# A change to a kernel

A Trainium2 kernel in raw Bass. Each change is traced through the code before it is run; then its result is given, and at the end why.

## The inputs

From the reference program:

~~~python
kernel_name = 'mk_adaln_ffn_d2_seqx_r4_35e4f6'
~~~

The reference program's inputs, by name, type and shape:

~~~text
x: float32 [8, 256, 1024]
itok_B_1_14: int32 [8]
itok_B_1_7: int32 [8]
L0_cond_weight: float32 [16, 1024, 1024]
L0_ffn_gamma: float32 [1024]
L0_ffn_beta: float32 [1024]
L0_ffn_w1: float32 [1024, 1024]
L0_ffn_b1: float32 [1024]
L0_ffn_w3: float32 [1024, 1024]
L0_ffn_b3: float32 [1024]
L1_cond_weight: float32 [1024, 1024]
L1_cond_bias: float32 [1024]
L1_cond_lora_a_weights: float32 [8, 16, 1024]
L1_cond_lora_b_weights: float32 [8, 1024, 16]
L1_cond_scaling_factors: float32 [8]
L1_ffn_W_res: float32 [16, 1024]
L1_ffn_W_pre: float32 [4, 1024]
L1_ffn_W_post: float32 [4, 1024]
L1_ffn_H_res_base: float32 [4, 4]
L1_ffn_H_pre_base: float32 [4]
L1_ffn_H_post_base: float32 [4]
L1_ffn_gate: float32 [1]
L1_ffn_W_branch: float32 [256, 256]
~~~

## The kernel

This version passes the check below. Parts that the changes do not touch are left out, as marked.

~~~python
from contextlib import ExitStack
import concourse.bass as bass
from concourse import mybir
F32 = mybir.dt.float32
F32R = mybir.dt.float32r
BF16 = mybir.dt.bfloat16
I32 = mybir.dt.int32
ALU = mybir.AluOpType
ACT = mybir.ActivationFunctionType
AX = mybir.AxisListType
P = 128
LN_EPS = 1e-5
# ... lines 13 to 18 left out
def adaln_ffn(nc, x_tok, x_tr, cond_w, ids_cond, ids_lora, gamma, beta, w1, b1, w3, b3, base_w, base_w_nat,
              lora_a, lora_bt, lora_b_nat, bias_row, bias_col, scaling, head_w, head_base, gate, branch_w, out):
    NB, _, NTOK, D = x_tok.shape
    KC = D // P
    PAIRS = KC // 2
    S = NTOK * P
# ... lines 25 to 36 left out
    HALF = NB // 2
# ... lines 38 to 44 left out
    def wait(eng, sem, n):
        if isinstance(n, int) and n <= 0:
            return
        eng.wait_ge(sem, n)
    with ExitStack() as ctx:
# ... lines 50 to 62 left out
        def sem(name):
            return ctx.enter_context(nc.semaphore(name))
        PS = ctx.enter_context(nc.psum_tensor("PS", [P, 8, H2], F32))
        T_BANK, O_BANK, LL_BANK, LG_BANK = 4, 6, 6, 7
# ... lines 67 to 69 left out
        xT_hi = sb("xT_hi", [P, KC, S], F32R)
        xT_lo = sb("xT_lo", [P, KC, S], F32R)
# ... lines 72 to 79 left out
        gate_c = sb("gate_c", [P, 4], F32)
# ... lines 81 to 87 left out
        vecs = sa("vecs", [P, 6, D], F32)
# ... lines 89 to 115 left out
        sq = sb("sq", [P, D], F32)
        xr = [sb(f"xr{t}", [P, D], F32) for t in range(NTOK)]
# ... lines 118 to 130 left out
        my = [sb(f"my{i}", [P, D], F32)[:, :] for i in range(MIX)]
        mr = [sb(f"mr{i}", [P, D], F32) for i in range(MIX)]
        dg = [sb(f"dg{i}", [P, NR, P], F32) for i in range(2)]
        rest.close()
        part_w.close()
        ny = [sb_in(ctx, f"ny{i}", [P, D], F32) for i in range(GROUP)]
        nr = [sb_in(ctx, f"nr{i}", [P, D], F32) for i in range(GROUP)]
        hflat = [h[:, :, :, :].rearrange("p t i j -> p (t i j)") for h in hres]
        vec_ld, ids_ld, ones_set = sem("vec_ld"), sem("ids_ld"), sem("ones_set")
        id_zero, id_set = sem("id_zero"), sem("id_set")
        misc_ld, wb_split, b_set, b_ld = sem("misc_ld"), sem("wb_split"), sem("b_set"), sem("b_ld")
        st_ld = [sem(f"st_ld{i}") for i in range(ST)]
        st_max, st_inv, st_q, st_T, st_ev = sem("st_max"), sem("st_inv"), sem("st_q"), sem("st_T"), sem("st_ev")
        swst, swld = sem("swst"), sem("swld")
        v_mm, v_sb, v_T, v_hi, v_lo = sem("v_mm"), sem("v_sb"), sem("v_T"), sem("v_hi"), sem("v_lo")
        c_mm, c_sb, c_st = sem("c_mm"), sem("c_sb"), sem("c_st")
        wld = [sem(f"wld{i}") for i in range(PAIRS)]
        whi_done, wlo_done, l0_pair, l0_evac = sem("whi_done"), sem("wlo_done"), sem("l0_pair"), sem("l0_evac")
        ln_step, ln_sqrt, q1_done, q2_done = sem("ln_step"), sem("ln_sqrt"), sem("q1_done"), sem("q2_done")
        t1_done, e1_done, m1_done, o1_done = sem("t1_done"), sem("e1_done"), sem("m1_done"), sem("o1_done")
        t3_done, e3_done, m3_done, o3_done = sem("t3_done"), sem("e3_done"), sem("m3_done"), sem("o3_done")
        g_pre, g_act, g_step = sem("g_pre"), sem("g_act"), sem("g_step")
        xr_ld, xb3_done, x1_done = sem("xr_ld"), sem("xb3_done"), sem("x1_done")
        x1_st = [sem(f"x1_st{t}") for t in range(NTOK)]
        x1n_ld = [sem(f"x1n_ld{t}") for t in range(NTOK)]
        xt_done, xh_done, xl_done = sem("xt_done"), sem("xh_done"), sem("xl_done")
        a_ld, a_hi, a_lo, e_ld, e_hi, e_lo = sem("a_ld"), sem("a_hi"), sem("a_lo"), sem("e_ld"), sem("e_hi"), sem("e_lo")
        ll_done, f_done, ls_done = sem("ll_done"), sem("f_done"), sem("ls_done")
        l1_done, lg_done, y_ev, ss_done = sem("l1_done"), sem("lg_done"), sem("y_ev"), sem("ss_done")
        hd_step, hd_sqrt, hd_exp, xp_step = sem("hd_step"), sem("hd_sqrt"), sem("hd_exp"), sem("xp_step")
        xpT_done, xph_done, xpl_done, br_done = sem("xpT_done"), sem("xph_done"), sem("xpl_done"), sem("br_done")
        xrb_ld, rr_done = sem("xrb_ld"), sem("rr_done")
        y_st = [sem(f"y_st{t}") for t in range(NTOK)]
        r_st = [sem(f"r_st{t}") for t in range(NTOK)]
        sk_step, sk_exp = sem("sk_step"), sem("sk_exp")
        k_step = [sem(f"k_step{i}") for i in range(2)]
        my_ld = [sem(f"my_ld{i}") for i in range(MIX)]
        o_st = [sem(f"o_st{i}") for i in range(MIX)]
        dg_done, pm_done, pm_ev, mx_acc = sem("dg_done"), sem("pm_done"), sem("pm_ev"), sem("mx_acc")
        n_ld = [sem(f"n_ld{i}") for i in range(GROUP)]
        n_st = sem("n_st")
        b_zero = sem("b_zero")
        gate_step, gate_exp = sem("gate_step"), sem("gate_exp")
# ... lines 174 to 184 left out
        def _(sp):
            sp.dma_start(ids[0:1, 0, :], ids_cond).then_inc(ids_ld, 16)
            sp.dma_start(ids[0:1, 1, :], ids_lora).then_inc(ids_ld, 16)
            def load_w(s, pr):
                a = sp.value_load(ids[0:1, 0, bass.ds(s, 1)], min_val=0, max_val=cond_w.shape[0] - 1)
                if s == HALF:
                    sp.wait_ge(wlo_done, pr + 1)
                else:
                    wait(sp, l0_pair, (s - 1) * PAIRS + pr + 1)
                src = cond_w[bass.ds(a, 1), :, 2 * pr:2 * pr + 2, :].rearrange("a p c n -> (a p) c n")
                sp.dma_start(w_raw[pr][:, :, :], src).then_inc(wld[pr], 16)
                xs = x_tr[s:s + 1, :, 2 * pr:2 * pr + 2, :].rearrange("a p c n -> (a p) c n")
                sp.dma_start(x_raw[pr][:, :, :], xs).then_inc(wld[pr], 16)
            def load_base(pr):
                sp.wait_ge(l0_pair, (HALF - 1) * PAIRS + pr + 1)
                sp.dma_start(w_raw[pr][:, :, :], base_w[:, 2 * pr:2 * pr + 2, :]).then_inc(wld[pr], 16)
# ... lines 201 to 209 left out
            def load_scales(w, v):
                sp.wait_ge(swst, 16 * (w + 1))
                sp.dma_start(vecs[:, v, :], sw_dram[w:w + 1].rearrange("w c p -> w (c p)").to_broadcast([P, D])
                             ).then_inc(swld, 16)
            def load_xres(s):
                wait(sp, x1_done, NTOK * s)
                sp.dma_start(xres[:, :, :], x_tok[bass.ds(s, 1), :, :, :].rearrange("a p t n -> (a p) t n")).then_inc(xr_ld, 16)
            def store_x1(s, t):
                sp.wait_ge(x1_done, NTOK * s + t + 1)
                sp.dma_start(x1_dram[bass.ds(NTOK * s + t, 1), :, :].rearrange("a p n -> (a p) n"),
                             x1buf[t][:, :]).then_inc(x1_st[t], 16)
            load_stage(0)
            load_stage(1)
            sp.wait_ge(ids_ld, 32)
# ... lines 224 to 241 left out
            load_w(1, 3)
            load_xres(0)
            load_w(2, 0)
            load_nat(0)
            load_nat(1)
            load_w(2, 1)
# ... lines 248 to 250 left out
            load_w(2, 2)
# ... lines 252 to 254 left out
            load_w(2, 3)
            load_nat(6)
            load_nat(7)
            def step_a(s):
                load_w(s + 1, 0)
                load_w(s + 1, 1)
                store_x1(s - 2, 0)
                load_w(s + 1, 2)
                store_x1(s - 2, 1)
                load_w(s + 1, 3)
                load_xres(s - 1)
# ... lines 266 to 279 stand in the diff
                    step_a_base(s)
                else:
                    step_a(s)
            sp.wait_ge(c_sb, 2)
# ... lines 284 to 292 stand in the diff
                sp.dma_start(x1n[t][:, :], x1_dram[bass.ds(NTOK * b + t, 1), :, :].rearrange("a p n -> (a p) n")
                             ).then_inc(x1n_ld[t], 16)
            def load_lora(b):
                a = sp.value_load(ids[0:1, 1, bass.ds(b, 1)], min_val=0, max_val=NA - 1)
                wait(sp, a_lo, b)
                sp.dma_start(a_st[:, :, :], lora_a[bass.ds(a, 1), :, :, :].rearrange("a p c r -> (a p) c r")).then_inc(a_ld, 16)
                wait(sp, e_lo, b)
                for r in (0, 32, 64):
                    sp.dma_start(estage[r:r + RANK, 0:D], lora_bt[bass.ds(a, 1), :, :].rearrange("a r n -> (a r) n")).then_inc(e_ld, 16)
                    sp.dma_start(estage[r:r + RANK, D:D + NH], c_dram[bass.ds(a, 1), :, :].rearrange("a r n -> (a r) n")).then_inc(e_ld, 16)
                    sp.dma_start(e_scale[r:r + RANK, :], scaling[bass.ds(a, 1), :].to_broadcast([RANK, 1])).then_inc(e_ld, 16)
            def load_xr(b):
                for t in range(NTOK):
                    wait(sp, r_st[t], 16 * b)
# ... lines 307 to 318 left out
            def step_b(b, first=False, last=False):
# ... lines 320 to 322 left out
                    for t in range(NTOK):
                        load_x1n(b + 1, t)
                    load_lora(b + 1)
# ... lines 326 to 332 stand in the diff
            store_x1(NB - 2, 1)
            load_xres(NB - 1)
            for t in range(NTOK):
                load_x1n(1, t)
            sp.wait_ge(b_set, 1)
            for r in (RANK, 32 + RANK, 64 + RANK):
                sp.dma_start(estage[r:r + 1, 0:D], bias_row).then_inc(b_ld, 16)
                sp.dma_start(estage[r:r + 1, D:D + NH], cb_dram).then_inc(b_ld, 16)
            sp.dma_start(wbst[:, :, :], branch_w).then_inc(b_ld, 16)
            load_lora(0)
            store_x1(NB - 1, 0)
            store_x1(NB - 1, 1)
# ... lines 345 to 359 left out
            sp.wait_ge(wlo_done, PAIRS)
            for j in range(MIX):
                load_mix(j)
            sp.wait_ge(l1_done, 4 * NB)
# ... lines 364 to 390 left out
        def _(pool):
            nc.gpsimd.memset(ident[:, :], 0.0).then_inc(id_zero, 1)
            pool.wait_ge(id_zero, 1)
            nc.gpsimd.affine_select(out=ident[:, :], in_=ident[:, :], compare_op=ALU.not_equal, fill=1.0,
                                    base=0, pattern=[[-1, P]], channel_multiplier=1).then_inc(id_set, 1)
            def split_lo(pr):
                pool.wait_ge(whi_done, pr + 1)
                nc.gpsimd.tensor_tensor(w_lo[pr][:, :, :], w_raw[pr][:, :, :], w_hi[pr][:, :, :],
                                        ALU.subtract).then_inc(wlo_done, 1)
            def add_b3(s):
                pool.wait_ge(xr_ld, 16 * (s + 1))
                for t in range(NTOK):
                    nc.gpsimd.tensor_tensor(xres[:, t, :], xres[:, t, :], vecs[:, V_B3, :], ALU.add).then_inc(xb3_done, 1)
            pool.wait_ge(vec_ld, 16 * 4)
            for s in range(HALF - 2):
                add_b3(s)
            split_lo(0)
            split_lo(1)
            add_b3(HALF - 2)
            split_lo(2)
            split_lo(3)
            for s in range(HALF - 1, NB):
                add_b3(s)
            def lora_lo(b):
                pool.wait_ge(a_hi, b + 1)
                nc.gpsimd.tensor_tensor(av_lo[:, :, 0:RANK], a_st[:, :, :], av_hi[:, :, 0:RANK],
                                        ALU.subtract).then_inc(a_lo, 1)
# ... lines 418 to 420 left out
        def _(act):
            def split_hi(pr):
                act.wait_ge(wld[pr], 32 * HALF + 16)
                nc.scalar.activation(w_hi[pr][:, :, :], w_raw[pr][:, :, :], ACT.Copy).then_inc(whi_done, 1)
            def evac_stage(m):
                wq = (w1q, w3q)[m // KC]
                for h in range(2):
                    act.wait_ge(st_T, 2 * m + h + 1)
                    nc.scalar.activation(wq[:, 4 * h:4 * h + 4, (m % KC) * P:(m % KC + 1) * P],
                                         PS[:, T_BANK + h, :].rearrange("p (c n) -> p c n", c=4),
                                         ACT.Identity, bias=round_c[:, 1:2]).then_inc(st_ev, 1)
            def evac_l0(s, t):
                act.wait_ge(l0_pair, PAIRS * (s + 1))
                wait(act, t1_done, 4 * (s - 1) + 2 * t + 2)
                nc.scalar.activation(hbuf[t][:, :].rearrange("p (b n) -> p b n", b=2), PS[:, 2 * t:2 * t + 2, :],
                                     ACT.Copy).then_inc(l0_evac, 1)
# ... lines 437 to 440 left out
            def quant1(s, t):
                act.wait_ge(ln_step, LN_OPS * (NTOK * s + t + 1))
                nc.scalar.activation(hbuf[t][:, :], hbuf[t][:, :], ACT.Identity, bias=round_c[:, 0:1],
                                     scale=lnst[:, t, 9:10]).then_inc(q1_done, 1)
# ... lines 445 to 451 left out
            def evac_T(s, t, which):
                done, ev = (t1_done, e1_done) if which == 1 else (t3_done, e3_done)
                if which == 1:
                    wait(act, m3_done, 4 * (s - 1) + 2 * t + 2)
                else:
                    act.wait_ge(m1_done, 4 * s + 2 * t + 2)
                for h in range(2):
                    act.wait_ge(done, 4 * s + 2 * t + h + 1)
                    nc.scalar.activation(qT[t][:, 4 * h:4 * h + 4, :],
                                         PS[:, T_BANK + h, :].rearrange("p (c n) -> p c n", c=4),
                                         ACT.Identity, bias=round_c[:, 1:2]).then_inc(ev, 1)
            act.wait_ge(ones_set, 1)
            for m in range(KC):
                evac_stage(m)
                if m == 3:
                    for v, src in ((V_GAMMA, gamma), (V_BETA, beta)):
# ... lines 468 to 475 stand in the diff
                act.dma_start(vecs[:, v, :], src.to_broadcast([P, D])).then_inc(vec_ld, 16)
            ln_root(0, 0)
            evac_stage(KC)
            evac_stage(KC + 1)
            quant1(0, 0)
            evac_stage(KC + 2)
            evac_stage(KC + 3)
            ln_root(0, 1)
            evac_T(0, 0, 1)
            quant1(0, 1)
            evac_stage(KC + 4)
            evac_stage(KC + 5)
            evac_T(0, 1, 1)
            gelu(0, 0)
            quant2(0, 0)
            gelu(0, 1)
            quant2(0, 1)
            evac_l0(1, 0)
# ... lines 494 to 499 stand in the diff
            def composites_1():
                act.wait_ge(v_mm, KC)
                nc.scalar.activation(vsb[0:NH, :].rearrange("p (b n) -> p b n", b=2), PS[0:NH, O_BANK:O_BANK + 2, :],
                                     ACT.Copy).then_inc(v_sb, 1)
            def composites_2():
                act.wait_ge(c_mm, 2)
                nc.scalar.activation(csb[:, 0, :], PS[:, O_BANK, 0:NH], ACT.Copy).then_inc(c_sb, 1)
                nc.scalar.activation(csb[0:1, 1, :], PS[0:1, O_BANK, NH:2 * NH], ACT.Copy).then_inc(c_sb, 1)
                act.wait_ge(v_T, 1)
# ... lines 509 to 527 stand in the diff
                evac_T(s - 1, 1, 1)
                gelu(s - 1, 0)
                quant2(s - 1, 0)
                if s == HALF - 1:
# ... lines 532 to 549 stand in the diff
                nc.scalar.activation(av_hi[:, :, 0:RANK], a_st[:, :, :], ACT.Copy).then_inc(a_hi, 1)
            def stack_hi(b):
                act.wait_ge(e_ld, 16 * 9 * (b + 1))
                wait(act, l1_done, 4 * b)
                wait(act, lg_done, b)
                nc.scalar.activation(es[0:LZ, :], estage[:, :], ACT.Copy, scale=e_scale[:, 0:1]).then_inc(e_hi, 1)
            def evac_ll(b):
                act.wait_ge(ll_done, b + 1)
                nc.scalar.activation(fbuf[:, :], PS[:, LL_BANK, 0:S], ACT.Copy)
                nc.scalar.activation(ls[0:RANK, :], PS[0:RANK, LL_BANK, 0:S], ACT.Copy)
                nc.scalar.activation(ls[32:32 + RANK, :], PS[0:RANK, LL_BANK, 0:S], ACT.Copy).then_inc(f_done, 1)
            def evac_y(b, t):
                for h in range(2):
                    act.wait_ge(l1_done, 4 * b + 2 * t + h + 1)
                    wait(act, y_st[t], 16 * b)
                    nc.scalar.activation(y[t][:, h * H2:(h + 1) * H2], PS[:, 2 * t + h, :], ACT.Copy).then_inc(y_ev, 1)
# ... lines 566 to 571 left out
            def head_exp(b):
                act.wait_ge(hd_step, HD_OPS * b + 11)
                nc.scalar.activation(hp[:, :, :, :], sm[:, :, :, :], ACT.Exp).then_inc(hd_exp, 1)
            def evac_xp(b):
                act.wait_ge(xpT_done, b + 1)
# ... lines 577 to 588 stand in the diff
            evac_T(NB - 1, 1, 1)
            for t in range(NTOK):
                gelu(NB - 1, t)
                quant2(NB - 1, t)
            for t in range(NTOK):
                evac_T(NB - 1, t, 3)
            def step_b(b, first=False, last=False):
# ... lines 596 to 601 left out
                if not last:
                    lora_hi(b + 1)
                    evac_xT(b + 1, 0)
                evac_y(b, 1)
                if not last:
                    evac_xT(b + 1, 1)
# ... lines 608 to 611 left out
            nc.scalar.activation(wb_hi[:, :, :], wbst[:, :, :], ACT.Copy).then_inc(wb_split, 1)
            lora_hi(0)
            def exponentials(g):
                act.wait_ge(sk_step, SK_OPS * g + 2)
                nc.scalar.activation(hres[g][:, :, :, :], skz[:, :, :, :], ACT.Exp, scale=INV_TAU).then_inc(sk_exp, 1)
# ... lines 617 to 619 left out
                nc.scalar.activation(hres[g][:, :, :, :], hres[g][:, :, :, :], ACT.Exp).then_inc(sk_exp, 1)
# ... lines 621 to 628 left out
            def diagonals(k):
                g, j = (0, k) if k < GROUP else (1, k - GROUP + BY_DVE)
                wait(act, pm_done, k - 1)
# ... lines 632 to 636 left out
            def evac_mix(k):
# ... lines 638 to 640 left out
                nc.scalar.activation(to[:, :].rearrange("p (b n) -> p b n", b=2), PS[:, b:b + 2, :], ACT.Copy).then_inc(pm_ev, 1)
# ... lines 642 to 656 left out
        def _(pe):
            pe.wait_ge(id_set, 1)
            def l0(s, pr):
                pe.wait_ge(wld[pr], 32 * s + 32 + (16 if s >= HALF else 0))
                if pr == 0:
                    wait(pe, l0_evac, NTOK * s)
                for c in range(2):
                    for t in range(NTOK):
                        for h in range(2):
                            mm = pe.matmul(PS[:, 2 * t + h, :], x_raw[pr][:, c, t * P:(t + 1) * P],
                                           w_raw[pr][:, c, h * H2:(h + 1) * H2],
                                           start=(pr == 0 and c == 0), stop=(pr == PAIRS - 1 and c == 1))
                mm.then_inc(l0_pair, 1)
            def stage_T(m):
                pe.wait_ge(st_q, m + 1)
                for h in range(2):
                    if m == KC + 4:
                        pe.wait_ge(e1_done, h + 1)
                    elif m == KC + 6:
                        pe.wait_ge(e1_done, 2 + h + 1)
                    else:
                        wait(pe, st_ev, 2 * (m - 1) + h + 1)
                    for c in range(4):
                        tr = pe.transpose(PS[:, T_BANK + h, c * P:(c + 1) * P],
                                          stage[m][:, (4 * h + c) * P:(4 * h + c + 1) * P], ident[:, :])
                    tr.then_inc(st_T, 1)
            def t_bank_free(s, t, which, h):
                if which == 1 and s == 0:
# ... lines 685 to 691 stand in the diff
                elif which == 1:
                    wait(pe, e3_done, 4 * (s - 1) + 2 + h + 1)
                else:
                    pe.wait_ge(e1_done, 4 * s + 2 + h + 1)
            def o_bank_free(s, t, which, h):
                if t == 1:
                    pe.wait_ge(o1_done if which == 1 else o3_done, 4 * s + h + 1)
                elif which == 1:
                    wait(pe, o3_done, 4 * (s - 1) + 2 + h + 1)
                else:
                    pe.wait_ge(o1_done, 4 * s + 2 + h + 1)
            def transposes(s, t, which):
                q, done, src = (q1_done, t1_done, hbuf) if which == 1 else (q2_done, t3_done, gbuf)
                pe.wait_ge(q, NTOK * s + t + 1)
                for h in range(2):
                    t_bank_free(s, t, which, h)
                    for c in range(4):
                        tr = pe.transpose(PS[:, T_BANK + h, c * P:(c + 1) * P],
                                          src[t][:, (4 * h + c) * P:(4 * h + c + 1) * P], ident[:, :])
                    tr.then_inc(done, 1)
            def product(s, t, which):
                ev, done, wq = (e1_done, m1_done, w1q) if which == 1 else (e3_done, m3_done, w3q)
                pe.wait_ge(ev, 4 * s + 2 * t + 2)
                for h in range(2):
                    o_bank_free(s, t, which, h)
                    for c in range(KC):
                        mm = pe.matmul(PS[:, O_BANK + h, :], qT[t][:, c, :], wq[:, c, h * H2:(h + 1) * H2],
                                       start=(c == 0), stop=(c == KC - 1))
                    mm.then_inc(done, 1)
# ... lines 721 to 762 left out
            def step_a(s):
                transposes(s - 2, 0, 3)
                l0(s, 0)
                if s == 3:
                    composites_2()
                    l0(s, 1)
                    pe.wait_ge(c_sb, 2)
                    pe.wait_ge(v_lo, 1)
                product(s - 2, 0, 3)
                transposes(s - 2, 1, 3)
                if s != 3:
                    l0(s, 1)
                product(s - 2, 1, 3)
                transposes(s - 1, 0, 1)
                l0(s, 2)
# ... lines 778 to 793 stand in the diff
                        tr = pe.transpose(PS[:, T_BANK + h, c * P:(c + 1) * P],
                                          x1n[t][:, (4 * h + c) * P:(4 * h + c + 1) * P], ident[:, :])
                    tr.then_inc(xt_done, 1)
            def low_and_heads(b):
                pe.wait_ge(xl_done, 4 * b + 4)
                pe.wait_ge(a_lo, b + 1)
                if isinstance(b, int) and b == 0:
                    pe.wait_ge(o3_done, 4 * NB)
                elif not (isinstance(b, int) and b == 1):
                    pe.wait_ge(rr_done, b * NTOK - NTOK)
                for i, (a, xx) in enumerate(((av_hi, xT_hi), (av_lo, xT_hi), (av_hi, xT_lo))):
# ... lines 805 to 808 left out
            def base(b, t, h):
                if isinstance(b, int) and b == 0:
                    pe.wait_ge(l0_evac, NTOK * (NB - 1) + t + 1)
                else:
                    pe.wait_ge(y_ev, b * 4 + (2 * t + h - 3))
                pe.wait_ge(xl_done, 4 * b + 2 * t + 2)
                for c in range(KC):
                    for xx, ws in ((xT_hi, w_hi), (xT_hi, w_lo), (xT_lo, w_hi)):
                        pe.matmul(PS[:, 2 * t + h, :], xx[:, c, t * P:(t + 1) * P],
                                  ws[c // 2][:, c % 2, h * H2:(h + 1) * H2],
                                  start=(c == 0 and xx is xT_hi and ws is w_hi), stop=False)
            def low_rank(b, t, h):
                pe.wait_ge(ls_done, b + 1)
                pe.wait_ge(e_lo, b + 1)
                pe.matmul(PS[:, 2 * t + h, :], ls[:, t * P:(t + 1) * P], es[:, h * H2:(h + 1) * H2],
                          start=False, stop=True).then_inc(l1_done, 1)
            def heads(b):
                wait(pe, xpl_done, b)
# ... lines 827 to 848 left out
            def step_b(b, first=False, last=False):
                base(b, 0, 0)
# ... lines 851 to 853 left out
                base(b, 0, 1)
# ... lines 855 to 858 left out
                base(b, 1, 0)
                low_rank(b, 1, 0)
                heads(b)
                if not last:
                    x_transposes(b + 1, 0)
                base(b, 1, 1)
# ... lines 865 to 883 stand in the diff
                product(NB - 1, t, 3)
            low_and_heads(0)
            for t in range(NTOK):
# ... lines 887 to 889 left out
            x_transposes(1, 0)
            x_transposes(1, 1)
# ... lines 892 to 921 left out
        def _(dve):
            nc.vector.memset(round_c[:, 0:1], ROUND)
            nc.vector.memset(round_c[:, 1:2], -ROUND).then_inc(ones_set, 1)
            nc.vector.memset(av_hi[:, :, :].bitcast(F32), 0.0)
            nc.vector.memset(av_lo[:, :, :].bitcast(F32), 0.0).then_inc(ones_set, 1)
            def quantise_stage(m):
                for u in (m, m + 1):
                    dve.wait_ge(st_ld[u], 16)
                    nc.vector.tensor_reduce(wsc[:, 0, u:u + 1], stage[u][:, :], AX.X, ALU.max,
                                            apply_absolute_value=True).then_inc(st_max, 1)
                for u in (m, m + 1):
                    dve.wait_ge(st_max, 2 * m + 1 + u - m)
                    nc.vector.tensor_scalar(wsc[:, 1, u:u + 1], wsc[:, 0, u:u + 1], 1.0 / QMAX, Q_FLOOR,
                                            ALU.mult, ALU.max).then_inc(st_max, 1)
                for u in (m, m + 1):
                    dve.wait_ge(st_max, 2 * m + 3 + u - m)
                    nc.vector.reciprocal(wsc[:, 2, u:u + 1], wsc[:, 1, u:u + 1]).then_inc(st_inv, 1)
                for u in (m, m + 1):
                    dve.wait_ge(st_inv, u + 1)
                    nc.vector.tensor_scalar(stage[u][:, :], stage[u][:, :], wsc[:, 2, u:u + 1], ROUND,
                                            ALU.mult, ALU.add).then_inc(st_q, 1)
            def layer_norm(s, t):
                k = LN_OPS * (NTOK * s + t)
                h = hbuf[t]
                dve.wait_ge(l0_evac, NTOK * s + t + 1)
                nc.vector.bn_stats(bnst[:, t, 0:6], h[:, 0:H2]).then_inc(ln_step, 1)
                nc.vector.bn_stats(bnst[:, t, 6:12], h[:, H2:D]).then_inc(ln_step, 1)
                dve.wait_ge(ln_step, k + 2)
                nc.vector.memset(lnst[:, t, 10:11], 0.0)
                nc.vector.bn_aggr(lnst[:, t, 0:2], bnst[:, t, :]).then_inc(ln_step, 1)
                dve.wait_ge(ln_step, k + 3)
                nc.vector.tensor_scalar(lnst[:, t, 2:3], lnst[:, t, 1:2], LN_EPS, None, ALU.add).then_inc(ln_step, 1)
                nc.vector.scalar_tensor_tensor(out=h[:, :], in0=h[:, :], scalar=lnst[:, t, 0:1], in1=vecs[:, V_GAMMA, :],
                                               op0=ALU.subtract, op1=ALU.mult).then_inc(ln_step, 1)
                dve.wait_ge(ln_sqrt, NTOK * s + t + 1)
                nc.vector.reciprocal(lnst[:, t, 4:5], lnst[:, t, 3:4]).then_inc(ln_step, 1)
                dve.wait_ge(ln_step, k + 6)
                nc.vector.tensor_scalar(lnst[:, t, 5:6], lnst[:, t, 4:5], lnst[:, t, 4:5], lnst[:, t, 2:3],
                                        ALU.mult, ALU.mult).then_inc(ln_step, 1)
                dve.wait_ge(ln_step, k + 7)
                nc.vector.tensor_scalar(lnst[:, t, 5:6], lnst[:, t, 5:6], -0.5, 1.5, ALU.mult, ALU.add).then_inc(ln_step, 1)
                dve.wait_ge(ln_step, k + 8)
                nc.vector.tensor_scalar(lnst[:, t, 6:7], lnst[:, t, 5:6], lnst[:, t, 4:5], None, ALU.mult).then_inc(ln_step, 1)
                dve.wait_ge(ln_step, k + 9)
                nc.vector.scalar_tensor_tensor(out=h[:, :], in0=h[:, :], scalar=lnst[:, t, 6:7], in1=vecs[:, V_BETA, :],
                                               op0=ALU.mult, op1=ALU.add).then_inc(ln_step, 1)
                dve.wait_ge(ln_step, k + 10)
                nc.vector.tensor_reduce(lnst[:, t, 7:8], h[:, :], AX.X, ALU.max, apply_absolute_value=True).then_inc(ln_step, 1)
                dve.wait_ge(ln_step, k + 11)
                nc.vector.tensor_scalar(lnst[:, t, 8:9], lnst[:, t, 7:8], 1.0 / QMAX, Q_FLOOR,
                                        ALU.mult, ALU.max).then_inc(ln_step, 1)
                dve.wait_ge(ln_step, k + 12)
                nc.vector.reciprocal(lnst[:, t, 9:10], lnst[:, t, 8:9]).then_inc(ln_step, 1)
            def finish_w1(s, t):
                j = NTOK * s + t
                g = gbuf[t]
                wait(dve, t3_done, 4 * (s - 1) + 2 * t + 2)
                for h in range(2):
                    dve.wait_ge(m1_done, 2 * j + h + 1)
                    nc.vector.scalar_tensor_tensor(out=g[:, h * H2:(h + 1) * H2], in0=PS[:, O_BANK + h, :],
                                                   scalar=lnst[:, t, 8:9], in1=vecs[:, V_SW1, h * H2:(h + 1) * H2],
                                                   op0=ALU.mult, op1=ALU.mult).then_inc(o1_done, 1)
                dve.wait_ge(o1_done, 2 * j + 2)
                nc.vector.tensor_tensor(g[:, :], g[:, :], vecs[:, V_B1, :], ALU.add).then_inc(g_pre, 1)
                dve.wait_ge(g_act, j + 1)
                nc.vector.tensor_reduce(q2st[:, t, 0:1], g[:, :], AX.X, ALU.max, apply_absolute_value=True).then_inc(g_step, 1)
                dve.wait_ge(g_step, G_OPS * j + 1)
                nc.vector.tensor_scalar(q2st[:, t, 1:2], q2st[:, t, 0:1], 1.0 / QMAX, Q_FLOOR,
                                        ALU.mult, ALU.max).then_inc(g_step, 1)
                dve.wait_ge(g_step, G_OPS * j + 2)
                nc.vector.reciprocal(q2st[:, t, 2:3], q2st[:, t, 1:2]).then_inc(g_step, 1)
            def finish_w3(s, t):
                j = NTOK * s + t
                wait(dve, x1_st[t], 16 * s)
                for h in range(2):
                    dve.wait_ge(m3_done, 2 * j + h + 1)
                    nc.vector.scalar_tensor_tensor(out=x1buf[t][:, h * H2:(h + 1) * H2], in0=PS[:, O_BANK + h, :],
                                                   scalar=q2st[:, t, 1:2], in1=vecs[:, V_SW3, h * H2:(h + 1) * H2],
                                                   op0=ALU.mult, op1=ALU.mult).then_inc(o3_done, 1)
                dve.wait_ge(o3_done, 2 * j + 2)
                dve.wait_ge(xb3_done, j + 1)
                nc.vector.tensor_tensor(x1buf[t][:, :], x1buf[t][:, :], xres[:, t, :], ALU.add).then_inc(x1_done, 1)
            for m in range(0, KC, 2):
                quantise_stage(m)
            dve.wait_ge(misc_ld, 2 * 16)
            nc.vector.tensor_scalar(gate_c[:, 1:2], gate_c[:, 0:1], -1.0, None, ALU.mult).then_inc(gate_step, 1)
            dve.wait_ge(gate_exp, 1)
            nc.vector.tensor_scalar(gate_c[:, 1:2], gate_c[:, 2:3], 1.0, None, ALU.add).then_inc(gate_step, 1)
            dve.wait_ge(gate_step, 2)
            nc.vector.reciprocal(gate_c[:, 2:3], gate_c[:, 1:2]).then_inc(gate_step, 1)
            dve.wait_ge(gate_step, 3)
            nc.vector.tensor_scalar(gate_c[:, 3:4], gate_c[:, 2:3], -1.0, 1.0, ALU.mult, ALU.add).then_inc(gate_step, 1)
            dve.wait_ge(gate_step, 4)
            quantise_stage(KC)
            quantise_stage(KC + 2)
            dve.wait_ge(vec_ld, 16 * 2)
            layer_norm(0, 0)
            quantise_stage(KC + 4)
            layer_norm(0, 1)
            quantise_stage(KC + 6)
            dve.wait_ge(vec_ld, 16 * 4)
            dve.wait_ge(swld, 16)
            finish_w1(0, 0)
            finish_w1(0, 1)
            def composites():
# ... lines 1027 to 1032 stand in the diff
                    dve.wait_ge(swld, 32)
                if s == 3:
                    composites()
                finish_w3(s - 2, 0)
# ... lines 1037 to 1051 stand in the diff
                                               in1=es[32:64, :], op0=ALU.mult, op1=ALU.subtract).then_inc(e_lo, 1)
                dve.wait_ge(f_done, b + 1)
                nc.vector.tensor_tensor(ls[LO:LO + RANK, :], PS[0:RANK, LL_BANK, 0:S], ls[0:RANK, :],
                                        ALU.subtract).then_inc(ls_done, 1)
            def softmaxes(b):
# ... lines 1057 to 1063 left out
                nc.vector.tensor_scalar(hd[:, 1, :], hd[:, 0, :], 1.0 / D, RMS_EPS, ALU.mult, ALU.add).then_inc(hd_step, 1)
# ... lines 1065 to 1082 left out
                nc.vector.tensor_tensor(sm[:, :, :, :], hl, smr[:, 0, :].rearrange("p (t k i) -> p t k i", t=NTOK, i=1)
                                        .to_broadcast([P, NTOK, 2, NS]), ALU.subtract).then_inc(hd_step, 1)
# ... lines 1085 to 1089 left out
                link(nc.vector.tensor_tensor(hp[:, :, :, :], hp[:, :, :, :], smr[:, 2, :].rearrange("p (t k i) -> p t k i", t=NTOK, i=1)
                                             .to_broadcast([P, NTOK, 2, NS]), ALU.mult))
                assert n[0] == HD_OPS
            def gather(b):
                wait(dve, xpT_done, b)
# ... lines 1095 to 1102 left out
            def lo_xp(b):
                dve.wait_ge(xph_done, b + 1)
                nc.vector.tensor_tensor(xpT_lo[:, :, :, :], PS[:, LG_BANK, :].rearrange("p (t c n) -> p t c n", t=NTOK, c=2),
                                        xpT_hi[:, :, :, :], ALU.subtract).then_inc(xpl_done, 1)
            def distribute(b):
                dve.wait_ge(xrb_ld, 16 * NTOK * (b + 1))
                dve.wait_ge(br_done, b + 1)
                for t in range(NTOK):
                    for r in range(NS):
                        ins = nc.vector.scalar_tensor_tensor(out=xr[t][:, r * C:(r + 1) * C], in0=PS[:, LL_BANK, t * C:(t + 1) * C],
                                                             scalar=hp[:, t, 1, r:r + 1], in1=xr[t][:, r * C:(r + 1) * C],
                                                             op0=ALU.mult, op1=ALU.add)
# ... lines 1115 to 1124 stand in the diff
            dve.wait_ge(m1_done, 4 * NB)
            nc.vector.memset(estage[:, :], 0.0)
            nc.vector.memset(e_scale[:, :], 1.0)
            nc.vector.memset(es[:, :].bitcast(F32), 0.0)
# ... lines 1129 to 1135 left out
            nc.vector.tensor_tensor(wb_lo[:, :, :], wbst[:, :, :], wb_hi[:, :, :], ALU.subtract).then_inc(wb_split, 1)
            def rows(v, n):
                return v.rearrange("p t (i o) -> p t i o", o=1).to_broadcast([P, n, NS, NS])
            def cols(v, n):
                return v.rearrange("p t (o j) -> p t o j", o=1).to_broadcast([P, n, NS, NS])
# ... lines 1141 to 1185 left out
            def sinkhorn_finish(g):
# ... lines 1187 to 1199 left out
                nc.vector.tensor_scalar(diag, diag, gate_c[:, 3:4], None, ALU.add).then_inc(sk_step, 1)
# ... lines 1201 to 1298 left out
~~~

## The check

Each version is built for the chip and then run in the instruction-level simulator with its race detector on. The run must end, and the outputs must be finite and agree with the reference within bounds. A version can fail by a data race, a semaphore race, a deadlock, NaN or inf, wrong values, a read of memory that it has not written, or a refusal by the build. The simulator fills memory that was never written with NaN and refuses most reads of bytes that still belong to an earlier tile. The race detector takes semaphore waits and drains, with what follows from them, as order. Queue order serves between TensorE's matmuls and transposes, except in the row-tile case below; on another engine it does not order a compute instruction's write after an earlier compute instruction's read, whatever the distance. It also counts as data races, when nothing orders them, two engines on one PSUM bank and 32-partition quadrant, reads included; two matmuls from different row tiles of one tiling mode into one bank and quadrant; and two Pool instructions in which different Q7 cores both read or both write the same 16 partitions, the cores being counted from each operand's start partition. A wait on an engine's compute instruction covers its earlier compute instructions. Most reads of SBUF or PSUM bytes last written under another tensor's name are refused, padding included.

## Change 1, to the kernel above

~~~diff
--- before.py
+++ after.py
@@ -266,14 +266,14 @@
             def step_a_base(s):
                 load_base(0)
                 store_x1(s - 2, 0)
+                load_base(1)
                 load_w(s + 1, 0)
-                load_base(1)
                 store_x1(s - 2, 1)
-                load_w(s + 1, 1)
                 load_base(2)
                 load_xres(s - 1)
+                load_w(s + 1, 1)
+                load_base(3)
                 load_w(s + 1, 2)
-                load_base(3)
                 load_w(s + 1, 3)
             for s in range(2, NB - 1):
                 if s + 1 == HALF:
@@ -284,9 +284,6 @@
             sp.dma_start(c_dram.rearrange("a r n -> (a r) n"), csb[:, 0, :]).then_inc(c_st, 16)
             sp.dma_start(cb_dram, csb[0:1, 1, :]).then_inc(c_st, 16)
             sp.wait_ge(c_st, 32)
-            store_x1(NB - 3, 0)
-            store_x1(NB - 3, 1)
-            load_xres(NB - 2)
             def load_x1n(b, t):
                 sp.wait_ge(x1_st[t], b * 16 + 16)
                 wait(sp, xt_done, b * 4 + (2 * t - 2))
@@ -326,7 +323,10 @@
                 if not first:
                     store_r(b - 1)
                 load_xr(b)
-            sp.wait_ge(l0_pair, PAIRS * NB)
+            store_x1(NB - 3, 0)
+            store_x1(NB - 3, 1)
+            load_xres(NB - 2)
+            sp.wait_ge(l0_pair, PAIRS * NB - 1)
             for t in range(NTOK):
                 load_x1n(0, t)
             store_x1(NB - 2, 0)
@@ -468,8 +468,6 @@
                         act.dma_start(vecs[:, v, :], src.to_broadcast([P, D])).then_inc(vec_ld, 16)
                     act.dma_start(hbase[:, :], head_base.to_broadcast([P, NH])).then_inc(misc_ld, 16)
                     act.dma_start(gate_c[:, 0:1], gate.to_broadcast([P, 1])).then_inc(misc_ld, 16)
-            act.wait_ge(gate_step, 1)
-            nc.scalar.activation(gate_c[:, 2:3], gate_c[:, 1:2], ACT.Exp).then_inc(gate_exp, 1)
             evac_l0(0, 0)
             evac_l0(0, 1)
             for v, src in ((V_B1, b1), (V_B3, b3)):
@@ -494,6 +492,8 @@
             evac_l0(1, 1)
             evac_stage(KC + 6)
             evac_stage(KC + 7)
+            act.wait_ge(gate_step, 1)
+            nc.scalar.activation(gate_c[:, 2:3], gate_c[:, 1:2], ACT.Exp).then_inc(gate_exp, 1)
             act.dma_start(w24[:, :, :], head_w).then_inc(misc_ld, 16)
             act.dma_start(bcol[:, :], bias_col).then_inc(misc_ld, 16)
             act.dma_start(bnat[:, :], lora_b_nat).then_inc(misc_ld, 16)
@@ -509,19 +509,27 @@
                 act.wait_ge(ones_set, 2)
                 nc.scalar.activation(av_hi[:, :, VC:VC + NH], PS[:, O_BANK + 1, 0:KC * NH].rearrange("p (c n) -> p c n", c=KC),
                                      ACT.Copy).then_inc(v_hi, 1)
+            def evac_xT(b, t):
+                for h in range(2):
+                    act.wait_ge(xt_done, 4 * b + 2 * t + h + 1)
+                    wait(act, l1_done, 4 * (b - 1) + 2 * t + 2)
+                    nc.scalar.activation(xT_hi[:, 4 * h:4 * h + 4, t * P:(t + 1) * P],
+                                         PS[:, T_BANK + h, :].rearrange("p (c n) -> p c n", c=4), ACT.Copy).then_inc(xh_done, 1)
             def step_a(s):
                 if s == 3:
                     composites_1()
                 ln_root(s - 1, 0)
                 evac_T(s - 2, 0, 3)
+                if s == HALF:
+                    split_hi(2)
                 quant1(s - 1, 0)
                 if s == 3:
                     composites_2()
-                if s == HALF:
-                    split_hi(3)
                 ln_root(s - 1, 1)
                 evac_T(s - 2, 1, 3)
                 quant1(s - 1, 1)
+                if s == HALF:
+                    split_hi(3)
                 evac_T(s - 1, 0, 1)
                 if s == HALF - 1:
                     split_hi(0)
@@ -532,18 +540,13 @@
                     split_hi(1)
                 evac_l0(s, 0)
                 evac_l0(s, 1)
+                if s == NB - 1:
+                    evac_xT(0, 0)
+                    evac_xT(0, 1)
                 gelu(s - 1, 1)
                 quant2(s - 1, 1)
-                if s == HALF - 1:
-                    split_hi(2)
             for s in range(2, NB):
                 step_a(s)
-            def evac_xT(b, t):
-                for h in range(2):
-                    act.wait_ge(xt_done, 4 * b + 2 * t + h + 1)
-                    wait(act, l1_done, 4 * (b - 1) + 2 * t + 2)
-                    nc.scalar.activation(xT_hi[:, 4 * h:4 * h + 4, t * P:(t + 1) * P],
-                                         PS[:, T_BANK + h, :].rearrange("p (c n) -> p c n", c=4), ACT.Copy).then_inc(xh_done, 1)
             def lora_hi(b):
                 act.wait_ge(a_ld, 16 * (b + 1))
                 wait(act, ll_done, b)
@@ -577,12 +580,10 @@
                 wait(act, br_done, b)
                 nc.scalar.activation(xpT_hi[:, :, :, :], PS[:, LG_BANK, :].rearrange("p (t c n) -> p t c n", t=NTOK, c=2),
                                      ACT.Copy).then_inc(xph_done, 1)
+            evac_T(NB - 2, 0, 3)
             ln_root(NB - 1, 0)
-            evac_T(NB - 2, 0, 3)
+            quant1(NB - 1, 0)
             evac_T(NB - 2, 1, 3)
-            quant1(NB - 1, 0)
-            evac_xT(0, 0)
-            evac_xT(0, 1)
             evac_T(NB - 1, 0, 1)
             ln_root(NB - 1, 1)
             quant1(NB - 1, 1)
@@ -685,7 +686,7 @@
                     pe.wait_ge(st_ev, 2 * (KC + 3 + 2 * t) + h + 1)
                 elif which == 3 and s == 0 and t == 0:
                     pe.wait_ge(st_ev, 2 * (KC + 7) + h + 1)
-                elif which == 1 and s == NB - 1 and t == 0:
+                elif which == 3 and s == NB - 2 and t == 0:
                     pe.wait_ge(xl_done, 2 + h + 1)
                 elif t == 1:
                     pe.wait_ge(e1_done if which == 1 else e3_done, 4 * s + h + 1)
@@ -778,16 +779,19 @@
                 product(s - 1, 0, 1)
                 transposes(s - 1, 1, 1)
                 l0(s, 3)
+                if s == NB - 1:
+                    x_transposes(0, 0)
+                    x_transposes(0, 1)
                 product(s - 1, 1, 1)
                 if s == 2:
                     composites_1()
-            for s in range(2, NB):
-                step_a(s)
             def x_transposes(b, t):
                 pe.wait_ge(x1n_ld[t], 16 * (b + 1))
                 for h in range(2):
-                    if t == 0 and isinstance(b, int) and b < 2:
-                        pe.wait_ge(e3_done, 4 * (NB - 2 + b) + 2 + h + 1)
+                    if t == 0 and isinstance(b, int) and b == 0:
+                        pe.wait_ge(e1_done, 4 * (NB - 2) + 2 + h + 1)
+                    elif t == 0 and isinstance(b, int) and b == 1:
+                        pe.wait_ge(e3_done, 4 * (NB - 1) + 2 + h + 1)
                     else:
                         pe.wait_ge(xl_done, b * 4 + (2 * t + h - 1))
                     for c in range(4):
@@ -865,19 +869,20 @@
                 low_rank(b, 1, 1)
                 if not last:
                     x_transposes(b + 1, 1)
-            for t in range(NTOK):
-                transposes(NB - 2, t, 3)
-                product(NB - 2, t, 3)
-            x_transposes(0, 0)
-            x_transposes(0, 1)
+            for s in range(2, NB):
+                step_a(s)
             pe.wait_ge(wlo_done, PAIRS)
             base(0, 0, 0)
+            transposes(NB - 2, 0, 3)
+            product(NB - 2, 0, 3)
+            base(0, 0, 1)
+            transposes(NB - 2, 1, 3)
+            product(NB - 2, 1, 3)
             transposes(NB - 1, 0, 1)
             product(NB - 1, 0, 1)
-            base(0, 0, 1)
+            base(0, 1, 0)
             transposes(NB - 1, 1, 1)
             product(NB - 1, 1, 1)
-            base(0, 1, 0)
             base(0, 1, 1)
             for t in range(NTOK):
                 transposes(NB - 1, t, 3)
@@ -1027,6 +1032,12 @@
                 dve.wait_ge(v_hi, 1)
                 nc.vector.tensor_tensor(av_lo[:, :, VC:VC + NH], PS[:, O_BANK + 1, 0:KC * NH].rearrange("p (c n) -> p c n", c=KC),
                                         av_hi[:, :, VC:VC + NH], ALU.subtract).then_inc(v_lo, 1)
+            def lo_xT(b, t):
+                for h in range(2):
+                    dve.wait_ge(xh_done, 4 * b + 2 * t + h + 1)
+                    nc.vector.tensor_tensor(xT_lo[:, 4 * h:4 * h + 4, t * P:(t + 1) * P],
+                                            PS[:, T_BANK + h, :].rearrange("p (c n) -> p c n", c=4),
+                                            xT_hi[:, 4 * h:4 * h + 4, t * P:(t + 1) * P], ALU.subtract).then_inc(xl_done, 1)
             def step_a(s):
                 layer_norm(s - 1, 0)
                 if s == 2:
@@ -1037,15 +1048,12 @@
                 layer_norm(s - 1, 1)
                 finish_w3(s - 2, 1)
                 finish_w1(s - 1, 0)
+                if s == NB - 1:
+                    lo_xT(0, 0)
+                    lo_xT(0, 1)
                 finish_w1(s - 1, 1)
             for s in range(2, NB):
                 step_a(s)
-            def lo_xT(b, t):
-                for h in range(2):
-                    dve.wait_ge(xh_done, 4 * b + 2 * t + h + 1)
-                    nc.vector.tensor_tensor(xT_lo[:, 4 * h:4 * h + 4, t * P:(t + 1) * P],
-                                            PS[:, T_BANK + h, :].rearrange("p (c n) -> p c n", c=4),
-                                            xT_hi[:, 4 * h:4 * h + 4, t * P:(t + 1) * P], ALU.subtract).then_inc(xl_done, 1)
             def lo_stacks(b):
                 dve.wait_ge(e_hi, b + 1)
                 nc.vector.scalar_tensor_tensor(out=es[32:64, :], in0=estage[32:64, :], scalar=e_scale[32:64, 0:1],
@@ -1115,10 +1123,8 @@
                     ins.then_inc(rr_done, 1)
             layer_norm(NB - 1, 0)
             finish_w3(NB - 2, 0)
-            lo_xT(0, 0)
+            layer_norm(NB - 1, 1)
             finish_w3(NB - 2, 1)
-            lo_xT(0, 1)
-            layer_norm(NB - 1, 1)
             finish_w1(NB - 1, 0)
             finish_w1(NB - 1, 1)
             dve.wait_ge(l0_pair, PAIRS * NB)
~~~

### Trace

1. Hunks in order.
 - SP `step_a_base`: reorders `load_base`, `load_w`, `store_x1` and `load_xres` (w_raw, x_raw, xres; wld, wlo_done, l0_pair).
 - SP: `store_x1(NB-3, ·)` and `load_xres(NB-2)` move below function definitions; the wait before `load_x1n(0, t)` drops to `PAIRS * NB - 1`.
 - ACT: the `gate_step` wait and the Exp on gate_c (incrementing gate_exp) leave the place before `evac_l0(0, 0)` and go after `evac_stage(KC + 7)`.
 - ACT: `evac_xT` is defined earlier; `split_hi(2)` and `split_hi(3)` move; `evac_xT(0, ·)` enters step NB-1 (banks 4, 5; xT_hi; xh_done).
 - ACT tail: `evac_T(NB-2, 0, 3)`, `ln_root` and `quant1` are reordered.
 - PE `t_bank_free`: the xl_done case moves to which 3, s = NB-2, t = 0.
 - PE: `x_transposes(0, ·)` enters step NB-1 with new waits; the step loop moves after the definitions; the tail is reordered.
 - DVE: `lo_xT(0, ·)` enters step NB-1; the tail is reordered.

2. SP `step_a_base`, taking s = HALF-1 = 3 with PAIRS = 4 as an example. `load_base(0)` waits l0_pair 13 and `load_base(1)` waits 14, both from `l0(3, 0)` and `l0(3, 1)`. `load_w(4, 0)` waits wlo_done 1, which follows `split_hi(0)` in ACT step 3, and base 0 is already issued. `load_w(4, 1)` needs wlo_done 2 from `split_hi(1)`, also in ACT step 3. Does `load_base(3)` behind it starve anything? `split_hi(3)` now stands in step 4, and PE gives `l0(3, 3)` without it. `load_w(4, 2)` waits wlo_done 3: Pool runs `add_b3(2)` first, fed by `load_xres(2)`, which SP issued before `load_w(4, 1)`. `split_hi(2)` follows `evac_T(2, 0, 3)`, whose transposes come before `l0(4, 2)` on PE. No cycle in this hunk.

3. Semaphore counts there. `split_hi` waits `32 * HALF + 16` on wld[pr]; the next increments on wld[pr] come from `load_w(HALF, pr)`, which is held by `sp.wait_ge(wlo_done, pr + 1)`, so no other increment can meet that wait. w_raw[pr] is overwritten only after the Pool subtraction. Closed.

4. The gate move. ACT after the change issues, in order: `evac_stage(0..KC-1)`, `evac_l0(0, 0)`, `evac_l0(0, 1)`, the b1/b3 DMAs, `ln_root(0, 0)`, `evac_stage(KC)`, and so on to `evac_stage(KC + 7)`; only then
 `act.wait_ge(gate_step, 1)` and `nc.scalar.activation(gate_c[:, 2:3], ... ACT.Exp).then_inc(gate_exp, 1)`.
 Question: who waits on gate_exp, and does anything ACT needs earlier lie behind that wait?

5. DVE, in lines the diff does not touch: `for m in range(0, KC, 2): quantise_stage(m)`, then `dve.wait_ge(misc_ld, 2 * 16)`, the negation of the gate (gate_step 1), then `dve.wait_ge(gate_exp, 1)`. After it stand the rest of the gate arithmetic, `dve.wait_ge(gate_step, 4)`, `quantise_stage(KC)`, `quantise_stage(KC + 2)`, `layer_norm(0, 0)`, and the rest. The DVE instruction stream does not pass an unmet wait, so none of those run before gate_exp reaches 1.

6. Counts with KC = 8 (the c-loops of 4 and `4 * h + c` give eight chunks). `quantise_stage(0, 2, 4, 6)` increments st_q eight times, to 8. `stage_T(8)` on PE begins with `pe.wait_ge(st_q, m + 1)`, that is 9, which only `quantise_stage(KC)` supplies. Up to m = 7, `stage_T` increments st_T twice per m, to 16.

7. ACT at `evac_stage(KC)`: `act.wait_ge(st_T, 2 * m + h + 1)` with m = 8, h = 0 needs 17. st_T stands at 16. The 17th increment needs `stage_T(8)`, which needs st_q 9, which needs DVE past `gate_exp >= 1`, which needs the Exp, and that sits behind `evac_stage(KC)` on ACT. The cycle is ACT → PE → DVE → ACT.

8. Could ACT stop even sooner? `ln_root(0, 0)` comes before `evac_stage(KC)`; its body is left out, but it takes the variance that `layer_norm(0, 0)` produces, and `layer_norm` is behind the same DVE wait. Either way the chain does not open. Could another increment of gate_exp release it? The only printed one is the moved activation, on a one-count semaphore; the old place was removed by the diff. Could ACT run the Exp ahead of the earlier waits? The Trainium skill's PSUM page says that the ScalarE and VectorE queues are strict FIFO, so no.

9. In the version before, Exp stood ahead of `evac_l0(0, 0)`, and its own needs were `gate_step >= 1` and the gate DMA issued at m == 3. DVE gave `gate_step` 1 after eight quantised stages, so the chain opened. The change moves the increment past its dependents while the DVE wait stays where it was.

10. The remaining places, briefly. SP `load_x1n(0, t)`: x1_st[t] 16 comes from early stores, and the xt_done waits are not positive. Before it, `store_x1(NB-3, ·)` needs `finish_w3(NB-3, ·)`, which DVE runs in step NB-1 ahead of `lo_xT(0, 0)`, and l0_pair PAIRS·NB-1 comes from `l0(NB-1, 2)`, ahead of `x_transposes(0, 0)` on PE. Whether x1n shares bytes with buffers still read by `l0(NB-1, 3)` is decided by left-out allocation lines.

11. T banks at step NB-1. `x_transposes(0, 0)` waits e1_done 4·(NB-2)+2+h+1, the evacuation of `transposes(NB-2, 1, 1)`. `x_transposes(0, 1)` waits xl_done 1+h, matching `lo_xT(0, 0)`. The next user, `transposes(NB-2, 0, 3)`, waits xl_done 2+h+1, matching `lo_xT(0, 1)`. Then `transposes(NB-1, 0, 1)` falls to the `which == 1` branch with e3_done 4·(NB-2)+2+h+1, the evacuation of (NB-2, 1, 3). These orders hold.

12. Engine order at step NB-1. ACT `evac_xT(0, 0)` stands after `evac_l0(NB-1, 1)` and before `gelu(NB-2, 1)`; PE issues `x_transposes` before `product(NB-2, 1, 1)`; DVE issues `lo_xT` before `finish_w1(NB-2, 1)`. All three agree, and no printed wait turns back on itself.

13. Weighing. The fault in steps 4 to 8 depends on no timing: DVE stops at `dve.wait_ge(gate_exp, 1)`, and ACT stops at or before `evac_stage(KC)`. It is met in the first stages, long before the reordered steady-state and tail code, and before any output exists. The possible aliasing of x1n is later and unseen. The forecast is a deadlock.

Verdict before the run: it deadlocks (chance of passing: 2 in 100).

### Result

The version deadlocked.

~~~text
DeadlockException: Deadlock detected!
simulate(): machine quiescent with 32 timeline(s) still parked — deadlock:
  core 0 I-1026: parked on SemWait { wait: SyncWait { sync_type: semaphore, id: 163, ant_name: Some("xr_ld"), wait_mode: sem_ge_imm, wait_value: Some(32), wait_reg: None }, receive_overhead_ns: 35 }
  core 0 I-1111: parked on SemWait { wait: SyncWait { sync_type: semaphore, id: 148, ant_name: Some("ln_step"), wait_mode: sem_ge_imm, wait_value: Some(4), wait_reg: None }, receive_overhead_ns: 8 }
[cut]
~~~

## Trying a fix

Steps 5 to 8 found it. In the cut message, `ln_step` 4 is likely ACT's left-out wait in `ln_root(0, 0)`; `xr_ld` 32 is Pool's `add_b3(1)`, starved downstream. The repair returns the Exp to its old place, which also keeps the b1/b3 DMAs behind `gate_step`.

~~~diff
--- before.py
+++ after.py
@@ -469,4 +469,6 @@
                     act.dma_start(hbase[:, :], head_base.to_broadcast([P, NH])).then_inc(misc_ld, 16)
                     act.dma_start(gate_c[:, 0:1], gate.to_broadcast([P, 1])).then_inc(misc_ld, 16)
+            act.wait_ge(gate_step, 1)
+            nc.scalar.activation(gate_c[:, 2:3], gate_c[:, 1:2], ACT.Exp).then_inc(gate_exp, 1)
             evac_l0(0, 0)
             evac_l0(0, 1)
@@ -493,6 +495,4 @@
             evac_stage(KC + 6)
             evac_stage(KC + 7)
-            act.wait_ge(gate_step, 1)
-            nc.scalar.activation(gate_c[:, 2:3], gate_c[:, 1:2], ACT.Exp).then_inc(gate_exp, 1)
             act.dma_start(w24[:, :, :], head_w).then_inc(misc_ld, 16)
             act.dma_start(bcol[:, :], bias_col).then_inc(misc_ld, 16)
~~~

The Exp again needs only the first eight stages and the gate DMA, so `gate_exp` reaches 1 before `ln_root(0, 0)` and DVE goes on. All counts stay the same. The bank waits and engine orders at step NB-1 and in the tail close on paper. The risk left is what the deadlock hid: `x1n` loaded at `PAIRS * NB - 1`, or `xT_hi` and `xT_lo` written earlier, may share bytes with buffers whose allocation lines are left out. Chance of passing: 77 in 100.

The patched version passed the check.

The run confirms that the Exp back before `evac_l0(0, 0)` opens the chain; the patched version was not run on a chip. It cures the fault and gives up only the later Exp. The try's "needs only the first eight stages and the gate DMA" is false: `misc_ld` 32 also counts the `hbase` DMA. `ln_step` 4 rests on left-out lines. Moving VectorE's gate arithmetic behind `finish_w1(0, 1)` is another place, with b1/b3 counted apart.

## Why change 1 failed

The deciding rule is from the Trainium skill's PSUM page: the ScalarE and VectorE queues are strict FIFO. An Exp queued behind work that needs VectorE past its wait on that same Exp is never issued. In the earlier kernel the Exp stood before `evac_l0(0, 0)`, ahead of all such work. By the code a chip would hang too; not run.

The trace in hindsight. The forecast was right. Steps 4 to 7 decided it, and step 7's counts hold. Step 8 raised an earlier stop at `ln_root(0, 0)`, whose body is left out, without settling it; the message's `ln_step` 4 points there. Step 9 lists the needs of the Exp without the `hbase` DMA, which `misc_ld` 32 also counts; the cycle does not depend on it. Step 10's doubt about x1n sharing bytes rested on left-out allocation lines. The failing run stopped too early to settle it; the patched version keeps the `PAIRS * NB - 1` wait and the moved `evac_xT` and `lo_xT`, and it passed the check.

To carry over. When an instruction that increments a semaphore is moved later in one engine's stream, find the wait on it in the other engine's stream and check whether anything now ahead of the moved instruction needs work queued behind that wait.
